# A change to a kernel

A Trainium2 kernel in raw Bass. Each change is traced through the code before it is run; then its result is given, and at the end why.

## The inputs

The reference program's inputs, by name, type and shape:

~~~text
L0_attn_a_x: float32 [8, 1024, 128]
L0_attn_a_Wqkv: float32 [384, 128]
L0_attn_a_bqkv: float32 [384]
L0_attn_a_gq: float32 [128]
L0_attn_a_gk: float32 [128]
L0_attn_a_Wout: float32 [128, 128]
L0_attn_a_bout: float32 [128]
L0_attn_a_gout: float32 [128]
L0_attn_b_time_decay: float32 [128]
L0_attn_b_time_first: float32 [128]
L0_attn_b_time_mix_k: float32 [1, 1, 128]
L0_attn_b_time_mix_v: float32 [1, 1, 128]
L0_attn_b_time_mix_r: float32 [1, 1, 128]
L0_attn_b_Wk: float32 [128, 128]
L0_attn_b_Wv: float32 [128, 128]
L0_attn_b_Wr: float32 [128, 128]
L0_attn_b_Wo: float32 [128, 128]
L0_ffn_Wr: float32 [8, 128]
L0_ffn_br: float32 [8]
L0_ffn_Wl1: float32 [8, 128, 512]
L0_ffn_bl1: float32 [8, 512]
L0_ffn_Wl2: float32 [8, 256, 128]
L0_ffn_bl2: float32 [8, 128]
L0_ffn_biases_N: float32 [8]
~~~

## The kernel

This version passes the check below. Parts that the changes do not touch are left out, as marked.

~~~python
from contextlib import ExitStack
import concourse.bass as bass
from concourse import mybir
F32 = mybir.dt.float32
F32R = mybir.dt.float32r
BF16 = mybir.dt.bfloat16
I32 = mybir.dt.int32
U32 = mybir.dt.uint32
ALU = mybir.AluOpType
ACT = mybir.ActivationFunctionType
AX = mybir.AxisListType
P = 128
BATCH, SEQ, D = 8, 1024, 128
TOKENS = BATCH * SEQ
TPC = 4
CHUNK = TPC * P
HALVES = SEQ // CHUNK
CHUNKS = TOKENS // CHUNK
TILES = TOKENS // P
HEADS, DH = 16, 8
NE, TOPK, HID = 8, 2, 256
# ... lines 22 to 24 left out
XPARTS = 2
XROWS = XPARTS * P
REGION = TOKENS + XROWS
STEP = 12
XTILES = -(-(TOKENS * TOPK // XROWS + NE - 1) // STEP) * STEP
SLOTS = 6
LOADED = XTILES
TILES_RUN = TOKENS * TOPK // XROWS + NE - 1
ROUNDS = XTILES // STEP
FINAL = TILES_RUN - (ROUNDS - 1) * STEP
# ... lines 35 to 37 left out
BT = HALVES * TPC
RING = 4
# ... lines 40 to 46 left out
K_IOTA = K_HEAD + HEADS
K_REGION = K_IOTA + NE
# ... lines 49 to 55 stand in the diff
    with ExitStack() as ctx:
        def sb(name, shape, dt=F32):
            return ctx.enter_context(nc.sbuf_tensor(name, shape, dt))
        def sem(name):
            return ctx.enter_context(nc.semaphore(name))
        def sem2(name):
            return [sem(f"{name}{c}") for c in range(HALVES)]
        def dram(name, shape, dt=F32):
            return nc.dram_tensor(name, shape, dt).ap()
        x1_dram = dram("x1_dram", [TOKENS, D])
        x3_dram = dram("x3_dram", [TOKENS, D])
# ... lines 67 to 69 left out
        k_sb = sb("k_sb", [P, K_ALL])
# ... lines 71 to 80 left out
        rope_c = sb("rope_c", [P, SEQ // P, 2 * D])
        rope_s = sb("rope_s", [P, SEQ // P, 2 * D])
# ... lines 83 to 87 left out
        ones_bf = sb("ones_bf", [P, P], BF16)
        tri_bf = sb("tri_bf", [P, P], BF16)
        ones8 = sb("ones8", [P, NE])
# ... lines 91 to 104 left out
        xin = halves("xin", [P, TPC, D])
        xold = halves("xold", [P, TPC, D])
        xmid = halves("xmid", [P, TPC, D])
        xsum = [xold, xmid]
# ... lines 109 to 111 left out
        stats = halves("stats", [P, TPC, 6])
        moment = halves("moment", [P, TPC, 2])
# ... lines 114 to 121 left out
        with nc.sbuf_tensor("rotated0", [P, TPC, 2 * D], F32) as rotated0, nc.sbuf_tensor("rotated1", [P, TPC, 2 * D], F32) as rotated1:
            rotated = [rotated0, rotated1]
        tile_up = [sb(f"tile_up{i}", [P, 2 * HID]) for i in range(WSLOTS)]
        rope2 = sb("rope2", [P, TPC, 2 * D])
        num = sb("num", [P, 1 + SEQ])
        den = sb("den", [P, 1 + SEQ])
        kf, onorm = ([a[:, 1 + c * CHUNK:1 + (c + 1) * CHUNK].rearrange("p (j d) -> p j d", d=D) for c in range(HALVES)]
                     for a in (num, den))
        out_squares = sb("out_squares", [P, TPC, D])
# ... lines 131 to 141 left out
        top_at = sb("top_at", [P, BT, 8], U32)
        top_f = sb("top_f", [P, BT, TOPK])
# ... lines 144 to 149 stand in the diff
        place_f = sb("place_f", [P, BT, TOPK])
        place_i = [sb(f"place_i{s}", [P, BT * TOPK], I32) for s in range(2)]
        score_all = sb("score_all", [P, TILES, NE])
        onehot_all = sb("onehot_all", [P, TILES, TOPK, NE])
# ... lines 154 to 177 stand in the diff
        result_row = [sb(f"result_row{i}", [P, XPARTS], I32) for i in range(SLOTS)]
# ... lines 179 to 185 stand in the diff
        y_num, y_den = (rope_c[:, i * TPC:(i + 1) * TPC, :].rearrange("p j n -> p (j n)") for i in range(2))
        y_b, e_r = (rope_s[:, i * TPC:(i + 1) * TPC, :].rearrange("p j n -> p (j n)") for i in range(2))
# ... lines 188 to 192 left out
        pair2 = lambda name, shape, dt: [sb(f"{name}{i}", shape, dt) for i in range(2)]
        xt = pair2("xt", [P, XROWS], F32)
# ... lines 195 to 204 stand in the diff
        tiles4 = lambda a: a.rearrange("p (j n) -> p j n", j=TPC)
        ps_half = [bank[0], bank[1]]
        ps_small = bank[2]
# ... lines 208 to 210 left out
        ps_den = [ps_turn[c][:, 0:TPC * HEADS].rearrange("p (j h) -> p j h", j=TPC) for c in range(HALVES)]
# ... lines 212 to 217 stand in the diff
        ps_r = pair(0)
        ps_turn3 = bank[3]
        ps_k, ps_v = pair(4), pair(6)
        consts_in, weights_in, rope_in, experts_in = sem("consts_in"), sem("weights_in"), sem("rope_in"), sem("experts_in")
        bias_in, split_out, rows_in, rows_zero = sem("bias_in"), sem("split_out"), sem("rows_in"), sem("rows_zero")
        dve_step, act_step, place_step = sem("dve_step"), sem("act_step"), sem("place_step")
        setup_done, split_done = sem("setup_done"), sem("split_done")
        x_loaded, xold_loaded, x_stored = sem2("x_loaded"), sem2("xold_loaded"), sem2("x_stored")
        var_ready, rstd_ready, h_ready, h_turned, ht_ready = (
            sem2("var_ready"), sem2("rstd_ready"), sem2("h_ready"), sem2("h_turned"), sem2("ht_ready"))
# ... lines 228 to 236 left out
        score_ready, member_ready, rank_ready = sem("score_ready"), sem("member_ready"), sem("rank_ready")
        place_ready = sem("place_ready")
        queued = [sem2(f"queued{s}_") for s in range(2)]
# ... lines 240 to 245 stand in the diff
        tile_up_in = [sem(f"tile_up_in{i}") for i in range(WSLOTS)]
        xtile_turned, up_ready, silu_ready, gated_ready = (
            sem("xtile_turned"), sem("up_ready"), sem("silu_ready"), sem("gated_ready"))
        y_ready, ytile_ready = sem("y_ready"), sem("ytile_ready")
        y_stored = [sem(f"y_stored{i}") for i in range(SLOTS)]
        results_in, place_taken = sem2("results_in"), sem("place_taken")
        gates_ready, gate_taken, weighted, first_added, xsum_ready = (
            sem("gates_ready"), sem("gate_taken"), sem2("weighted"), sem2("first_added"), sem2("xsum_ready"))
        k_ready, v_ready, r_ready = sem("k_ready"), sem("v_ready"), sem("r_ready")
        past_ex, gap_ready, now_ex, er_ready = sem("past_ex"), sem("gap_ready"), sem("now_ex"), sem("er_ready")
        clamped, den_ready, root_ready, inverted = sem("clamped"), sem("den_ready"), sem("root_ready"), sem("inverted")
        ev_ready = sem("ev_ready")
# ... lines 258 to 265 stand in the diff
        FIRST, SECOND = 0, 1
# ... lines 267 to 274 left out
        LAST = ROUNDS - 1
        GATED_FIRST, YTILE_FIRST = 1, 2
        def done(f, t):
            return t + (1 + f * TILES_RUN)
        def uses(slots, at):
# ... lines 280 to 285 stand in the diff
        ROPE = [(cos_sb, cosine), (sin_sb, sine), (gqk_sb[:], g_qk), (gqks_sb[:], g_qk_swapped)]
# ... lines 287 to 291 left out
        def _(sp):
# ... lines 293 to 302 left out
            def load_results(chunk, dst, loaded):
                rows_of = result_dram[bass.ds(chunk * (CHUNK * TOPK), CHUNK * TOPK), :]
                sp.dma_start(dst.rearrange("p (j k) d -> p j k d", k=TOPK),
                             rows_of.rearrange("(j p k) d -> p j k d", p=P, k=TOPK)).then_inc(loaded, 16)
# ... lines 307 to 315 left out
            def experts(f):
# ... lines 317 to 322 left out
                def load(t, i):
                    row = sp.value_load(tile_row[0:1, bass.ds(t, 1)], min_val=0, max_val=NE * REGION - XROWS)
                    sp.dma_start(xtile[i][:], queue_dram[bass.ds(row, XROWS), :].rearrange("(h p) w -> p h w", p=P)).then_inc(xtile_in[i], 16)
                for t in range(SLOTS):
                    load(t, t)
# ... lines 328 to 343 stand in the diff
                    sp.dma_start(xold[c][:], rows(x, m * HALVES + c)).then_inc(xold_loaded[c], 16)
            for c in range(HALVES):
                sp.wait_ge(h_ready[c], 1)
                sp.dma_start(xin[c][:], rows(x, HALVES + c)).then_inc(x_loaded[c], 16)
            with sp.Fori(1, BATCH - 1) as m:
                for c in range(HALVES):
                    sp.wait_ge(h_ready[c], m + 1)
                    sp.dma_start(xin[c][:], rows(x, m * HALVES + (HALVES + c))).then_inc(x_loaded[c], 16)
                next_residual(m)
            next_residual(BATCH - 1)
            for c in range(HALVES):
                store(c, BATCH, x1_dram, BATCH - 1)
# ... lines 356 to 370 stand in the diff
                load_sums(b + 2)
            for b in range(BATCH - 2, BATCH + 1):
# ... lines 373 to 397 stand in the diff
                slot = at % SPACERS
# ... lines 399 to 404 left out
            def scatter(m, s):
                pool.wait_ge(place_ready, m)
                pool.sem_inc(place_taken, 1)
                for c in range(HALVES):
                    for j in range(TPC):
                        for k in range(TOPK):
                            at = (c * TPC + j) * TOPK + k
# ... lines 412 to 415 left out
            def experts(f):
                def step(n, i, count):
# ... lines 418 to 450 left out
            def combine(c, b, s):
                pool.wait_ge(x_loaded[c], b * 16 + 16 * BATCH)
                pool.wait_ge(weighted[c], b)
                y = back_x[c].rearrange("p (j k) d -> p j k d", k=TOPK)
                total = xsum[s][c]
                nc.gpsimd.tensor_tensor(total[:], xin[c][:], y[:, :, 0, :], ALU.add).then_inc(first_added[c], 1)
                pool.wait_ge(first_added[c], b)
                nc.gpsimd.tensor_tensor(total[:], total[:], y[:, :, 1, :], ALU.add).then_inc(xsum_ready[c], 1)
            def sums(b, s):
                for c in range(HALVES):
# ... lines 461 to 469 stand in the diff
                scatter(n * 2 + (1 + BATCH), 1)
# ... lines 471 to 477 left out
        def _(act):
            step = [0]
            def begin():
                act.sem_clear(act_step)
                step[0] = 0
            def settle(ins):
                step[0] += 1
                ins.then_inc(act_step, 1)
                act.wait_ge(act_step, step[0])
# ... lines 487 to 559 left out
            def plan(f):
                if f == FIRST:
                    act.wait_ge(weights_in, 16 * len(WEIGHTS))
# ... lines 563 to 568 stand in the diff
                    act.wait_ge(up_ready, done(f, t))
# ... lines 570 to 577 left out
                def steps(n, left):
                    first = n * STEP
                    e = read(mybir.EngineType.Activation, tile_expert[0:1, bass.ds(first + 2 + WSLOTS, min(STEP, left - 2 - WSLOTS))], NE - 1)
                    for i in range(min(STEP, left)):
                        if i + 2 < left:
                            silu_up(first + i + 2, i + 2)
                        if i + 2 + WSLOTS < left:
# ... lines 585 to 590 stand in the diff
                    weights(t, e[t])
# ... lines 592 to 596 left out
                    empty_x(t + 2, t + 2)
# ... lines 598 to 623 stand in the diff
                for c in range(HALVES):
                    normalise(c, scale_ready, b, xsum[s], rstd, shift, hmix, h_ready)
            def sequence(c, b):
                act.wait_ge(h_turned[c], b + BATCH)
                nc.scalar.activation(hseq[:, 1 + c * CHUNK:1 + (c + 1) * CHUNK], ps_turn3, ACT.Copy).then_inc(ht_ready[c], 1)
# ... lines 629 to 690 left out
            attention(BATCH - 1, BATCH, None)
# ... lines 692 to 703 stand in the diff
            with act.Fori(0, 2) as n:
# ... lines 705 to 710 left out
# ... lines 711 to 719 stand in the diff
# ... lines 720 to 775 left out
            def attention(done, turned, ahead, s=0):
                both = range(HALVES)
# ... lines 778 to 805 left out
                if done is not None:
# ... lines 807 to 813 stand in the diff
# ... lines 814 to 837 left out
                def steps(n, left):
                    e = read(mybir.EngineType.PE, tile_expert[0:1, bass.ds(n * STEP, STEP)], NE - 1)
                    for i in range(min(STEP, left)):
                        if i + 2 < left:
                            up(n, i + 2)
                        if i + 4 < left:
                            turn_x(n, i + 4)
                        down(n, i, e[i])
# ... lines 846 to 917 left out
            experts(FIRST)
# ... lines 919 to 924 stand in the diff
            with pe.Fori(0, 2) as n:
# ... lines 926 to 937 left out
        def _(dve):
            step = [0]
            def begin():
                dve.sem_clear(dve_step)
                step[0] = 0
# ... lines 943 to 948 left out
            def settle(ins):
                need(mark(ins))
# ... lines 951 to 960 left out
            def moments(src, stats, moment, ready):
                counted = []
                for c in both:
                    for j in range(TPC):
                        last = nc.vector.bn_stats(stats[c][:, j, :], src[c][:, j, :])
                    counted.append(mark(last))
                for c in both:
                    need(counted[c])
                    for j in range(TPC):
                        last = nc.vector.bn_aggr(moment[c][:, j, :], stats[c][:, j, :])
                    last.then_inc(ready[c], 1)
# ... lines 972 to 975 left out
            def scales_in(m):
                scales(m, moment, rstd_ready, rstd, shift, scale_ready)
# ... lines 978 to 992 left out
            def choose(m, f, s, before=0):
                at = m * BT - (1 + f * BATCH) * BT
# ... lines 995 to 1012 left out
                nc.vector.tensor_tensor(member[:], onehot[:, :, 0, :], onehot[:, :, 1, :], ALU.add).then_inc(member_ready, 1)
# ... lines 1014 to 1024 stand in the diff
                nc.vector.tensor_reduce(place_f[:], picked[:], AX.X, ALU.add).then_inc(place_step, 1)
                dve.wait_ge(place_step, m * PLACE_STEPS)
                nc.vector.tensor_copy(place_i[s][:], place_f[:].rearrange("p j k -> p (j k)")).then_inc(place_ready, 1)
# ... lines 1028 to 1055 stand in the diff
                if f == FIRST:
# ... lines 1057 to 1060 left out
                settle(nc.vector.tensor_reduce(gate_w[:], big, AX.X, ALU.add))
# ... lines 1062 to 1067 stand in the diff
                    dve.wait_ge(xtile_in[slot], loaded(f, n, SLOTS, i))
                    dve.wait_ge(y_stored[slot], stored_before(f, n, i))
# ... lines 1070 to 1073 left out
                def gate(n, i):
# ... lines 1075 to 1079 left out
                def add_bias(n, i, e):
                    dve.wait_ge(y_ready, done(f, n * STEP + i))
# ... lines 1082 to 1097 stand in the diff
                    take_bias(t, e[t])
                for t in range(3):
# ... lines 1100 to 1108 stand in the diff
                nc.vector.tensor_tensor(rotated[c][:], qkv[c][:, :, 0:2 * D], rope_c[:, at, :], ALU.mult)
# ... lines 1110 to 1143 left out
            def attention(done, turned, ahead, s=0, before=0):
# ... lines 1145 to 1156 left out
                if turned is not None:
                    dve.wait_ge(vk_ready, turned)
                    nc.vector.tensor_tensor(state[:, 0:D], ps_vk[:, 0:D], k_sb[:, K_BLOCK:K_BLOCK + P], ALU.mult)
                    nc.vector.tensor_scalar(state[:, D:RES_W], k_sb[:, K_HEAD:K_HEAD + HEADS], ps_vk[:, D:D + 1], None, ALU.mult).then_inc(state_ready, 1)
                if ahead is not None:
                    rotate(0, ahead)
# ... lines 1163 to 1173 stand in the diff
                return mark(nc.vector.tensor_tensor_scan(top[:, after], w_sb[:].to_broadcast([P, SEQ]), ps_k, top[:, 0:1], ALU.add, ALU.max))
            def gaps(row, scanned):
                need(scanned)
                nc.vector.tensor_tensor(gap, ps_k, top[:, before], ALU.subtract).then_inc(gap_ready, 1)
# ... lines 1178 to 1203 left out
            def mixing(b, s, before, routed=True, ahead=True, two_ahead=True):
# ... lines 1205 to 1219 left out
                for c in both:
# ... lines 1221 to 1227 stand in the diff
            for c in both:
                dve.wait_ge(x_loaded[c], 16)
# ... lines 1230 to 1257 left out
            for c in range(HALVES):
# ... lines 1259 to 1264 stand in the diff
            attention(None, 1, 2)
# ... lines 1266 to 1270 left out
            attention(BATCH, None, None, 0, BATCH // 2 - 1)
# ... lines 1272 to 1279 stand in the diff
            with dve.Fori(0, 2) as n:
# ... lines 1281 to 1284 left out
            mixing(8, 0, 7, ahead=False, two_ahead=False)
# ... lines 1286 to 1307 stand in the diff
    from concourse.bass_utils import run_bass_kernel_spmd
# ... lines 1309 to 1313 left out
    at = lambda name: a["L0_attn_a_" + name]
# ... lines 1315 to 1322 left out
    consts = np.zeros((P, K_ALL), np.float32)
# ... lines 1324 to 1327 left out
    consts[:, K_HEAD:K_HEAD + HEADS] = feature[:, None] // DH == np.arange(HEADS)[None, :]
# ... lines 1329 to 1335 stand in the diff
    arrays = {
# ... lines 1337 to 1358 left out
~~~

## The check

Each version is built for the chip and then run in the instruction-level simulator with its race detector on. The run must end, and the outputs must be finite and agree with the reference within bounds. A version can fail by a data race, a semaphore race, a deadlock, NaN or inf, wrong values, a read of memory that it has not written, or a refusal by the build. The simulator fills memory that was never written with NaN and refuses most reads of bytes that still belong to an earlier tile.

## Change 1, to the kernel above

~~~diff
--- before.py
+++ after.py
@@ -49,7 +49,11 @@
 K_PART = K_REGION + NE
 K_TILE = K_PART + 1
 K_TOKEN = K_TILE + LOADED
-K_ALL = K_TOKEN + TILES
+GROUPS = BATCH * NE
+K_BAND = K_TOKEN + TILES
+K_JUMP = K_BAND + GROUPS
+K_NEXT = K_JUMP + GROUPS
+K_ALL = K_NEXT + P
 V_DECAY, V_FIRST, V_MIXK, V_MIXV, V_MIXR = range(5)
 def program(nc, x, cosine, sine, consts, w_qkv, w_out, g_qk, g_qk_swapped, g_out, bias_cols, w_router,
             router_rows, w_up, w_down, up_bias, down_bias, channel, w_k, w_v, w_r, w_o, out):
@@ -144,6 +148,7 @@
         onehot = sb("onehot", [P, BT, TOPK, NE])
         member = sb("member", [P, BT, NE], BF16)
         seen = sb("seen", [P, NE], BF16)
+        seen_by = sb("seen_by", [P, GROUPS], BF16)
         seen_new = sb("seen_new", [P, NE])
         place8 = sb("place8", [P, BT, NE])
         picked = sb("picked", [P, BT, TOPK, NE])
@@ -154,24 +159,23 @@
         flat = lambda a: a[:].rearrange("p j n -> p (j n)")
         big = flat(rope2).rearrange("p (t k e) -> p t k e", k=TOPK, e=NE)
         small_a = squares[:].rearrange("p a j n -> p (a j n)")[:, 0:TILES * NE].rearrange("p (t e) -> p t e", e=NE)
-        past, past_j = (flat(rotated[i])[:, 0:(NE - 1) * LOADED].rearrange("p (e t) -> p e t", e=NE - 1) for i in range(2))
         cos_sb, sin_sb = (flat(rotated[i]).rearrange("p (t d) -> p t d", d=D) for i in range(2))
         top_all = sb("top_all", [P, TILES])
         gate_w = sb("gate_w", [P, TILES, TOPK])
         gate_sum = sb("gate_sum", [P, TILES])
         gate_all = sb("gate_all", [P, TILES, TOPK])
         count = sb("count", [P, NE])
-        count_i = sb("count_i", [P, NE], I32)
-        ntile_i = sb("ntile_i", [P, NE], I32)
-        ntile = sb("ntile", [P, NE])
-        cum = sb("cum", [P, NE])
-        cum_rows = sb("cum_rows", [P, NE])
-        jump = sb("jump", [P, NE])
+        group_i = sb("group_i", [GROUPS, 1], I32)
+        started_i = sb("started_i", [GROUPS, 1], I32)
+        started = sb("started", [GROUPS, 1])
+        ends = sb("ends", [GROUPS, 2])
+        past = sb("past", [GROUPS, LOADED])
+        jump = sb("jump", [GROUPS, P])
         tail_f = sb("tail_f", [P, NE])
         tail_i = sb("tail_i", [P, NE], I32)
         last_row = sb("last_row", [P, 1])
         expert_all = sb("expert_all", [P, LOADED])
-        row_f, row_g = (out_squares[:].rearrange("p j n -> p (j n)")[0:1, i * LOADED:(i + 1) * LOADED] for i in range(2))
+        row_g = sb("row_g", [1, LOADED])
         tile_row = sb("tile_row", [1, LOADED], I32)
         tile_expert = sb("tile_expert", [1, LOADED], I32)
         xtile = [sb(f"xtile{i}", [P, XPARTS, ROW_W]) for i in range(SLOTS)]
@@ -179,7 +183,6 @@
         ytile = [sb(f"ytile{i}", [P, XPARTS, D]) for i in range(SLOTS)]
         back_x = [qkv[c][:].rearrange("p j n -> p (j n)")[:, 0:TPC * TOPK * D].rearrange("p (m d) -> p m d", d=D) for c in range(HALVES)]
         gate = sb("gate", [P, BT * TOPK])
-        gate4 = sb("gate4", [P, RING * TPC * TOPK])
         final_out = xold + xmid
         hseq = sb("hseq", [P, 1 + SEQ])
         top = sb("top", [P, 1 + SEQ])
@@ -195,10 +198,8 @@
         gated = [sb(f"gated{i}", [P, HCH, XROWS]) for i in range(GSLOTS)]
         tile_bias = [sb(f"tile_bias{i}", [P, 2 * HCH]) for i in range(STEP)]
         expo = sb("expo", [P, 4, SEQ])
-        final_x = ([a.rearrange("p (j d) -> p j d", d=D) for t in (rope_c, rope_s) for a in
-                    (t[:].rearrange("p j n -> p (j n)")[:, i * CHUNK:(i + 1) * CHUNK] for i in range(TPC))]
-                   + [a[:, 1 + i * CHUNK:1 + (i + 1) * CHUNK].rearrange("p (j d) -> p j d", d=D)
-                      for a in (hseq, top, num, den) for i in range(HALVES)])
+        final_x = [rope_c[:].rearrange("p j n -> p (j n)")[:, i * CHUNK:(i + 1) * CHUNK].rearrange("p (j d) -> p j d", d=D)
+                   for i in range(RING)]
         final_y = back_x + [expo[:, i, :].rearrange("p (m d) -> p m d", d=D) for i in range(2)]
         banks = ctx.enter_context(nc.psum_tensor("banks", [P, 8, CHUNK], F32))
         bank = [banks[:, i, :] for i in range(8)]
@@ -212,6 +213,10 @@
         ps_score = ps_small[:, 0:BT * NE].rearrange("p (j e) -> p j e", e=NE)
         ps_rank = ps_small[:, 64:64 + BT * NE].rearrange("p (j e) -> p j e", e=NE)
         ps_count = ps_small[:, 128:128 + NE]
+        ps_group = ps_small[0:GROUPS, 136:137]
+        ps_ends = ps_small[0:GROUPS - 1, 144:146]
+        ps_row = ps_small[:, 160:160 + LOADED]
+        ps_expert = ps_small[:, 256:256 + LOADED]
         ps_up = [banks[:, 2 * i:2 * i + 2, :].rearrange("p a (h n) -> p (a h) n", n=XROWS) for i in range(2)]
         ps_xt, ps_y = ([a[:, 0:XROWS] for a in bank[i:i + 2]] for i in (4, 6))
         pair = lambda i: banks[:, i:i + 2, :].rearrange("p a n -> p (a n)")
@@ -240,6 +245,7 @@
         seen_ready, count_ready, tail_ready, tails_queued = (
             sem("seen_ready"), sem("count_ready"), sem("tail_ready"), sem("tails_queued"))
         spaced = sem("spaced")
+        started_ready, ends_ready, past_ready, entries_ready = sem("started_ready"), sem("ends_ready"), sem("past_ready"), sem("entries_ready")
         table_ready, gate_in, gate_exp = sem("table_ready"), sem("gate_in"), sem("gate_exp")
         xtile_in = [sem(f"xtile_in{i}") for i in range(SLOTS)]
         xt_ready, bias_ready = sem("xt_ready"), sem("bias_ready")
@@ -258,8 +264,7 @@
         summed = sem2("summed")
         rwkv_ready, mixed_ready = sem2("rwkv_ready"), sem2("mixed_ready")
         final_in, out_stored = ([sem(f"{name}{i}") for i in range(RING)] for name in ("final_in", "out_stored"))
-        final_x_in = sem("final_x_in")
-        final_weighted, final_first, final_ready = sem("final_weighted"), sem("final_first"), sem("final_ready")
+        final_ready = sem("final_ready")
         block = ctx.enter_context(nc.Block())
         def rows(dram_ap, chunk):
             return dram_ap[bass.ds(chunk * CHUNK, CHUNK), :].rearrange("(j p) d -> p j d", p=P)
@@ -280,6 +285,9 @@
             return -(-(TILES_RUN - at % slots) // slots)
         def loaded(f, n, slots, at):
             return n * (16 * (STEP // slots)) + 16 * (f * uses(slots, at) + at // slots + 1)
+        def needed(m):
+            return m * NE + (NE - 1)
+        FIRST_USES, SECOND_USES, FINAL_FIRST = 6, 2, 1
         def stored_before(f, n, at):
             return n * (16 * XPARTS * (STEP // SLOTS)) + 16 * (XPARTS * (f * uses(SLOTS, at) + at // SLOTS) + 1)
         FIRST_USED = [(k_sb[:], consts), (wqkv_sb[:], w_qkv)]
@@ -328,16 +336,64 @@
                 def reload(n, i):
                     sp.wait_ge(gated_ready, done(f, n * STEP + i) + GATED_FIRST)
                     load(n * STEP + (i + SLOTS), i % SLOTS)
-                with sp.Fori(0, LAST) as n:
-                    for i in range(STEP):
-                        reload(n, i)
-                for i in range(FINAL - SLOTS):
-                    reload(LAST, i)
-                for i in range(SLOTS):
-                    sp.wait_ge(y_stored[i], 16 * (XPARTS * uses(SLOTS, i) * (f + 1) + 1))
+                def landed(n, tiles):
+                    for i in range(SLOTS):
+                        sp.wait_ge(y_stored[i], n * (16 * XPARTS * (STEP // SLOTS)) + 16 * (XPARTS * (f * uses(SLOTS, i) + -(-(tiles - i) // SLOTS)) + 1))
                 if f == FIRST:
+                    with sp.Fori(0, LAST) as n:
+                        for i in range(STEP):
+                            reload(n, i)
+                    landed(0, needed(1))
                     for c in range(HALVES):
                         load_results(c, back_x[c], results_in[c])
+                    for i in range(FINAL - SLOTS):
+                        reload(LAST, i)
+                    landed(0, needed(2))
+                    load_sums(1)
+                    landed(0, TILES_RUN)
+                else:
+                    for i in range(STEP):
+                        reload(0, i)
+                    for n in range(1, LAST):
+                        for i in range(STEP):
+                            reload(n, i)
+                            if i == STEP // 2:
+                                landed(n, needed(1) - STEP)
+                                load_final(n, 0)
+                        store_final(n, 0, n)
+                    load_final(LAST, 0)
+                    for i in range(FINAL - SLOTS):
+                        reload(LAST, i)
+                        if i == 2:
+                            landed(0, needed(6))
+                            load_final(6, 2)
+                    store_final(5, 0, 5)
+                    landed(0, needed(7))
+                    load_final(7, 0)
+                    store_final(6, 2, 6)
+                    load_final_x(8, 2)
+                    landed(0, TILES_RUN)
+                    load_final_y(8, 2)
+                    store_final(7, 0, 7)
+                    store_final(8, 2, 8)
+            def load_final_x(m, i):
+                for c in range(HALVES):
+                    sp.dma_start(final_x[i + c], rows(x3_dram, m * HALVES + (c - HALVES))).then_inc(final_in[i + c], 16)
+            def load_final_y(m, i):
+                for c in range(HALVES):
+                    load_results(m * HALVES + (c - HALVES), final_y[i + c], final_in[i + c])
+            def load_final(m, i):
+                load_final_x(m, i)
+                load_final_y(m, i)
+            def store_final(m, i, count):
+                for c in range(HALVES):
+                    sp.wait_ge(final_ready, FINAL_FIRST + count * HALVES + (c + 1 - HALVES))
+                    sp.dma_start(rows(out, m * HALVES + (c - HALVES)), final_out[i + c][:]).then_inc(out_stored[i + c], 16)
+            def load_sums(m):
+                for c in range(HALVES):
+                    sp.wait_ge(xsum_ready[c], m)
+                    sp.dma_start(xin[c][:], rows(x1_dram, m * HALVES + c)).then_inc(x_loaded[c], 16)
+                    load_results(m * HALVES + c, back_x[c], results_in[c])
             def next_residual(m):
                 for c in range(HALVES):
                     store(c, m, x1_dram, m - 1)
@@ -356,15 +412,9 @@
                 sp.wait_ge(x_stored[c], 16 * (BATCH + 1))
                 sp.dma_start(xin[c][:], rows(x1_dram, c)).then_inc(x_loaded[c], 16)
             experts(FIRST)
-            def load_sums(m):
-                for c in range(HALVES):
-                    sp.wait_ge(xsum_ready[c], m)
-                    sp.dma_start(xin[c][:], rows(x1_dram, m * HALVES + c)).then_inc(x_loaded[c], 16)
-                    load_results(m * HALVES + c, back_x[c], results_in[c])
             def store_sums(b):
                 for c in range(HALVES):
                     store(c, b + BATCH, x3_dram, b - 1)
-            load_sums(1)
             load_sums(2)
             with sp.Fori(1, BATCH - 2) as b:
                 store_sums(b)
@@ -373,25 +423,10 @@
                 store_sums(b)
             for c in range(HALVES):
                 sp.wait_ge(x_stored[c], 16 * (2 * BATCH + 1))
-            for chunk in range(CHUNKS):
-                sp.dma_start(final_x[chunk], rows(x3_dram, chunk)).then_inc(final_x_in, 16)
             experts(SECOND)
-            def load_final(i, chunk):
-                load_results(chunk, final_y[i], final_in[i])
-            def store_final(i, chunk):
-                sp.dma_start(rows(out, chunk), final_out[i][:]).then_inc(out_stored[i], 16)
-            for i in range(RING):
-                load_final(i, i)
-            with sp.Fori(1, CHUNKS // RING) as n:
-                for i in range(RING):
-                    sp.wait_ge(final_ready, n * RING + (i + 1 - RING))
-                    load_final(i, n * RING + i)
-                    store_final(i, n * RING + (i - RING))
-            for i in range(RING):
-                sp.wait_ge(final_ready, CHUNKS - RING + i + 1)
-                store_final(i, CHUNKS - RING + i)
-            for i in range(RING):
-                sp.wait_ge(out_stored[i], 16 * (CHUNKS // RING + 1))
+            for i in range(HALVES):
+                sp.wait_ge(out_stored[i], 16 * (FIRST_USES + 1))
+                sp.wait_ge(out_stored[HALVES + i], 16 * (SECOND_USES + 1))
         @block.gpsimd
         def _(pool):
             def space(at, count):
@@ -461,9 +496,6 @@
                     pool.wait_ge(summed[c], b - 2)
                     pool.sem_inc(place_taken, 1)
                     combine(c, b, s)
-            for b in (1, 2):
-                for c in range(HALVES):
-                    combine(c, b, b % 2)
             sums(3, 1)
             with pool.Fori(0, 2) as n:
                 sums(n * 2 + 4, 0)
@@ -563,6 +595,21 @@
                     nc.scalar.activation(exp_decay[:], ch_sb[:, V_DECAY:V_DECAY + 1], ACT.Exp)
                 act.wait_ge(gate_in, f + 1)
                 nc.scalar.activation(small_a, small_a, ACT.Exp).then_inc(gate_exp, 1)
+            def take_gates(m):
+                nc.scalar.activation(gate[:].rearrange("p (j k) -> p j k", k=TOPK),
+                                     gate_all[:, bass.ds(m * BT - BT, BT), :], ACT.Copy).then_inc(gate_taken, 1)
+                act.wait_ge(gate_taken, m)
+            def weigh(c, m):
+                act.wait_ge(results_in[c], m * 16)
+                for at in range(TPC * TOPK):
+                    col = c * TPC * TOPK + at
+                    last = nc.scalar.activation(back_x[c][:, at, :], back_x[c][:, at, :], ACT.Copy, scale=gate[:, col:col + 1])
+                last.then_inc(weighted[c], 1)
+            def weight(m):
+                take_gates(m)
+                for c in range(HALVES):
+                    weigh(c, m)
+                act.wait_ge(weighted[HALVES - 1], m)
             def experts(f):
                 def silu_up(t, i):
                     act.wait_ge(bias_ready, done(f, t))
@@ -585,6 +632,19 @@
                             weights(i + 2 + WSLOTS, e[i])
                         if i + 4 < left:
                             empty_x(first + i + 4, i + 4)
+                        if left == FINAL and f == FIRST:
+                            if i == 1:
+                                act.wait_ge(gates_ready, 1)
+                                take_gates(1)
+                            if i in (1, 2):
+                                weigh(i - 1, 1)
+                            if i == 6:
+                                act.wait_ge(weighted[HALVES - 1], 1)
+                                take_gates(2)
+                            if i in (6, 7):
+                                weigh(i - 6, 2)
+                            if i == 7:
+                                act.wait_ge(weighted[HALVES - 1], 2)
                 act.wait_ge(table_ready, f + 1)
                 e = read(mybir.EngineType.Activation, tile_expert[0:1, 0:2 + WSLOTS], NE - 1)
                 for t in range(WSLOTS):
@@ -598,26 +658,6 @@
                 with act.Fori(0, LAST) as n:
                     steps(n, 2 * STEP)
                 steps(LAST, FINAL)
-            def weigh(y, g, done, first=0, step=1):
-                for at in range(first, TPC * TOPK, step):
-                    last = nc.scalar.activation(y[:, at, :], y[:, at, :], ACT.Copy, scale=g[:, at:at + 1])
-                last.then_inc(done, 1)
-            def weight(m):
-                nc.scalar.activation(gate[:].rearrange("p (j k) -> p j k", k=TOPK),
-                                     gate_all[:, bass.ds(m * BT - BT, BT), :], ACT.Copy).then_inc(gate_taken, 1)
-                act.wait_ge(gate_taken, m)
-                for c in range(HALVES):
-                    act.wait_ge(results_in[c], m * 16)
-                    weigh(back_x[c], gate[:, c * TPC * TOPK:(c + 1) * TPC * TOPK], weighted[c])
-                act.wait_ge(weighted[HALVES - 1], m)
-            def weight_final(n):
-                nc.scalar.activation(gate4[:].rearrange("p (j k) -> p j k", k=TOPK),
-                                     gate_all[:, bass.ds(n * (RING * TPC) - RING * TPC, RING * TPC), :], ACT.Copy).then_inc(gate_taken, 1)
-                act.wait_ge(gate_taken, n + BATCH)
-                for i in range(RING):
-                    act.wait_ge(final_in[i], n * 16)
-                    weigh(final_y[i], gate4[:, i * TPC * TOPK:(i + 1) * TPC * TOPK], final_weighted, 1, TOPK)
-                act.wait_ge(final_weighted, n * RING)
             def normalise_in(b, s):
                 for c in range(HALVES):
                     inverse_deviations(c, b + BATCH, var_ready, moment, rstd, rstd_ready)
@@ -692,12 +732,9 @@
             attention(BATCH, None, None)
             plan(FIRST)
             experts(FIRST)
-            act.wait_ge(gates_ready, 1)
-            weight(1)
             normalise_in(1, 1)
             for c in range(HALVES):
                 sequence(c, 1)
-            weight(2)
             clamp_past(1)
             exponentials(1)
             mixing(1, 1, None, routed=False)
@@ -711,9 +748,6 @@
             route(8, 0, 7, lambda c: None)
             plan(SECOND)
             experts(SECOND)
-            act.wait_ge(gates_ready, 2)
-            with act.Fori(1, CHUNKS // RING + 1) as n:
-                weight_final(n)
         @block.tensor
         def _(pe):
             def turn(dst, src):
@@ -807,7 +841,14 @@
                     ranks(done)
             def plan(f):
                 pe.wait_ge(seen_ready, (f + 1) * BATCH)
+                nc.tensor.matmul(ps_group, seen_by[:], ones_bf[:, 0:1], start=True, stop=True)
                 nc.tensor.matmul(ps_count, ones_bf[:], seen[:], start=True, stop=True).then_inc(count_ready, 1)
+                pe.wait_ge(started_ready, f + 1)
+                nc.tensor.matmul(ps_ends[:, 0:1], k_sb[0:GROUPS, K_BAND:K_BAND + GROUPS - 1], started[:], start=True, stop=True)
+                nc.tensor.matmul(ps_ends[:, 1:2], k_sb[0:GROUPS, K_JUMP:K_JUMP + GROUPS - 1], started[:], start=True, stop=True).then_inc(ends_ready, 1)
+                pe.wait_ge(past_ready, f + 1)
+                nc.tensor.matmul(ps_row, jump[0:GROUPS - 1, :], past[0:GROUPS - 1, :], start=True, stop=True)
+                nc.tensor.matmul(ps_expert, k_sb[0:GROUPS - 1, K_NEXT:K_NEXT + P], past[0:GROUPS - 1, :], start=True, stop=True).then_inc(entries_ready, 1)
             def experts(f):
                 def up(n, i):
                     t = n * STEP + i
@@ -919,6 +960,7 @@
             turn_in(BATCH + 1)
             keys(0, 1)
             keys(1, 1).then_inc(k_ready, 1)
+            pe.wait_ge(ytile_ready, done(FIRST, TILES_RUN - 1) + YTILE_FIRST)
             project(ps_v, 1).then_inc(v_ready, 1)
             project(ps_r, 2).then_inc(r_ready, 1)
             mixing(1, 1, routed=False)
@@ -1014,11 +1056,13 @@
                 for c in both:
                     nc.vector.tensor_copy(hffn[s][c][:, :, D + 1], top_f[:, c * TPC:(c + 1) * TPC, 1])
                 nc.vector.tensor_copy(onehot_all[:, bass.ds(at, BT), :, :], onehot[:])
-            def place(m, s):
+            def place(m, f, s):
+                at = m * NE - (1 + f * BATCH) * NE
                 dve.wait_ge(rank_ready, m)
                 nc.vector.tensor_reduce(seen_new[:], member[:].rearrange("p j e -> p e j"), AX.X, ALU.add)
                 nc.vector.tensor_tensor(place8[:], ps_rank, k_sb[:, None, K_REGION:K_REGION + NE].to_broadcast([P, BT, NE]), ALU.add).then_inc(place_step, 1)
                 dve.wait_ge(place_step, m * PLACE_STEPS - 2)
+                nc.vector.tensor_tensor(seen_by[:, bass.ds(at, NE)], seen[:], seen_new[:], ALU.add)
                 nc.vector.tensor_tensor(seen[:], seen[:], seen_new[:], ALU.add).then_inc(seen_ready, 1)
                 nc.vector.tensor_tensor(picked[:], onehot[:], place8[:, :, None, :].to_broadcast([P, BT, TOPK, NE]), ALU.mult).then_inc(place_step, 1)
                 dve.wait_ge(place_step, m * PLACE_STEPS - 1)
@@ -1028,28 +1072,25 @@
             def plan(f):
                 begin()
                 dve.wait_ge(count_ready, f + 1)
-                settle(nc.vector.tensor_copy(count[:], ps_count))
+                nc.vector.tensor_copy(count[:], ps_count)
+                settle(nc.vector.tensor_scalar(group_i[:], ps_group, float(XROWS - 1), None, ALU.add))
+                settle(nc.vector.tensor_scalar(started_i[:], group_i[:], XROWS.bit_length() - 1, None, ALU.arith_shift_right))
+                nc.vector.tensor_copy(started[:], started_i[:]).then_inc(started_ready, 1)
                 nc.vector.memset(seen[:], 0.0)
-                nc.vector.tensor_scalar(tail_f[:], count[:], k_sb[:, K_PART:K_PART + 1], None, ALU.add)
-                settle(nc.vector.tensor_scalar(count_i[:], count[:], float(XROWS - 1), None, ALU.add))
-                nc.vector.tensor_tensor(tail_f[:], tail_f[:], k_sb[:, K_REGION:K_REGION + NE], ALU.add)
-                settle(nc.vector.tensor_scalar(ntile_i[:], count_i[:], XROWS.bit_length() - 1, None, ALU.arith_shift_right))
+                settle(nc.vector.tensor_scalar(tail_f[:], count[:], k_sb[:, K_PART:K_PART + 1], None, ALU.add))
+                settle(nc.vector.tensor_tensor(tail_f[:], tail_f[:], k_sb[:, K_REGION:K_REGION + NE], ALU.add))
                 nc.vector.tensor_copy(tail_i[:], tail_f[:]).then_inc(tail_ready, 1)
-                settle(nc.vector.tensor_copy(ntile[:], ntile_i[:]))
-                settle(nc.vector.tensor_tensor_scan(cum[:], ones8[:], ntile[:], 0.0, ALU.mult, ALU.add))
-                nc.vector.tensor_scalar(cum_rows[:], cum[:], float(XROWS), None, ALU.mult)
-                nc.vector.tensor_scalar(jump[:], ntile[:], -float(XROWS), float(REGION), ALU.mult, ALU.add)
-                settle(nc.vector.tensor_scalar(last_row[:], count[:, NE - 1:NE], float((NE - 1) * REGION), None, ALU.add))
-                tile_at = k_sb[:, K_TILE:K_TILE + LOADED]
-                shape = [P, NE - 1, LOADED]
-                settle(nc.vector.tensor_tensor(past, tile_at[:, None, :].to_broadcast(shape),
-                                               cum_rows[:, 0:NE - 1, None].to_broadcast(shape), ALU.is_ge))
-                settle(nc.vector.tensor_tensor(past_j[0:1], past[0:1], jump[0:1, 0:NE - 1, None].to_broadcast([1, NE - 1, LOADED]), ALU.mult))
-                nc.vector.tensor_reduce(expert_all[:], past.rearrange("p e t -> p t e"), AX.X, ALU.add)
-                settle(nc.vector.tensor_reduce(row_f, past_j[0:1].rearrange("p e t -> p t e"), AX.X, ALU.add))
-                nc.vector.tensor_copy(tile_expert[:], expert_all[0:1, :])
-                settle(nc.vector.tensor_tensor(row_g, row_f, tile_at[0:1], ALU.add))
-                nc.vector.tensor_scalar(tile_row[:], row_g, last_row[0:1, :], None, ALU.min).then_inc(table_ready, 1)
+                nc.vector.tensor_scalar(last_row[:], count[:, NE - 1:NE], float((NE - 1) * REGION), None, ALU.add)
+                dve.wait_ge(ends_ready, f + 1)
+                settle(nc.vector.tensor_copy(ends[0:GROUPS - 1, :], ps_ends))
+                nc.vector.tensor_scalar(past[0:GROUPS - 1, :], k_sb[0:GROUPS - 1, K_TILE:K_TILE + LOADED], ends[0:GROUPS - 1, 0:1], None, ALU.is_ge)
+                nc.vector.tensor_scalar(jump[0:GROUPS - 1, :], k_sb[0:GROUPS - 1, K_NEXT:K_NEXT + P], float(REGION // XROWS), ends[0:GROUPS - 1, 1:2],
+                                        ALU.mult, ALU.add).then_inc(past_ready, 1)
+                dve.wait_ge(entries_ready, f + 1)
+                settle(nc.vector.tensor_tensor(row_g[:], ps_row[0:1, :], k_sb[0:1, K_TILE:K_TILE + LOADED], ALU.add))
+                nc.vector.tensor_copy(tile_expert[:], ps_expert[0:1, :])
+                nc.vector.tensor_copy(expert_all[:], ps_expert)
+                nc.vector.tensor_scalar(tile_row[:], row_g[:], float(XROWS), last_row[0:1, :], ALU.mult, ALU.min).then_inc(table_ready, 1)
                 settle(nc.vector.tensor_reduce(top_all[:], score_all[:], AX.X, ALU.max))
                 nc.vector.tensor_tensor(small_a, score_all[:], top_all[:, :, None].to_broadcast([P, TILES, NE]), ALU.subtract).then_inc(gate_in, 1)
                 dve.wait_ge(gate_exp, f + 1)
@@ -1062,6 +1103,33 @@
                 settle(nc.vector.tensor_tensor(gate_sum[:], gate_w[:, :, 0], gate_w[:, :, 1], ALU.add))
                 settle(nc.vector.reciprocal(gate_sum[:], gate_sum[:]))
                 nc.vector.tensor_tensor(gate_all[:], gate_w[:], gate_sum[:, :, None].to_broadcast([P, TILES, TOPK]), ALU.mult).then_inc(gates_ready, 1)
+            def combine(c, b, s):
+                dve.wait_ge(x_loaded[c], b * 16 + 16 * BATCH)
+                dve.wait_ge(weighted[c], b)
+                y = back_x[c].rearrange("p (j k) d -> p j k d", k=TOPK)
+                total = xsum[s][c]
+                nc.vector.tensor_tensor(total[:], xin[c][:], y[:, :, 0, :], ALU.add).then_inc(first_added[c], 1)
+                dve.wait_ge(first_added[c], b)
+                nc.vector.tensor_tensor(total[:], total[:], y[:, :, 1, :], ALU.add).then_inc(xsum_ready[c], 1)
+            def way_in_moments(b, s):
+                for c in both:
+                    dve.wait_ge(xsum_ready[c], b)
+                moments(xsum[s], stats, moment, var_ready)
+            def final_sums(m, c, i, use):
+                if c == 0:
+                    dve.wait_ge(final_ready, m * HALVES + (FINAL_FIRST - HALVES))
+                    settle(nc.vector.tensor_copy(gate[:].rearrange("p (j k) -> p j k", k=TOPK), gate_all[:, bass.ds(m * BT - BT, BT), :]))
+                y = final_y[i].rearrange("p (j k) d -> p j k d", k=TOPK)
+                dve.wait_ge(out_stored[i], use * 16)
+                dve.wait_ge(final_in[i], use * 32)
+                for k in range(TOPK):
+                    for j in range(TPC):
+                        col = (c * TPC + j) * TOPK + k
+                        last = nc.vector.scalar_tensor_tensor(final_out[i][:, j, :], y[:, j, k, :], gate[:, col:col + 1],
+                                                              (final_out if k else final_x)[i][:, j, :], ALU.mult, ALU.add)
+                    if k == 0:
+                        settle(last)
+                last.then_inc(final_ready, 1)
             def experts(f):
                 def place_rows(n, i):
                     slot = i % SLOTS
@@ -1082,16 +1150,32 @@
                     dve.wait_ge(y_stored[i % SLOTS], stored_before(f, n, i))
                     nc.vector.tensor_tensor(ytile[i % SLOTS][:], ps_y[i % 2].rearrange("p (h d) -> p h d", d=D),
                                             down_bias_sb[:, bass.ds(e * D, D)][:, None, :].to_broadcast([P, XPARTS, D]), ALU.add).then_inc(ytile_ready, 1)
-                def steps(n, left):
+                def steps(n, left, batch=None):
                     e = read(mybir.EngineType.DVE, tile_expert[0:1, bass.ds(n * STEP, min(STEP + 4, left))], NE - 1)
                     for i in range(min(STEP, left)):
                         if i + 2 < left:
                             gate(n, i + 2)
+                        if left == FINAL and f == FIRST and i == FINAL - 1:
+                            scales_in(BATCH + 1)
                         add_bias(n, i, e[i])
                         if i + 3 < left:
                             place_rows(n, i + 3)
                         if i + 4 < left:
                             take_bias(i + 4, e[i + 4])
+                        if left == FINAL and f == FIRST:
+                            if i in (2, 3):
+                                combine(i - 2, 1, 1)
+                            if i == 4:
+                                way_in_moments(1, 1)
+                            if i in (7, 8):
+                                combine(i - 7, 2, 0)
+                        elif left == FINAL:
+                            if i in (2, 3):
+                                final_sums(5, i - 2, i - 2, 5)
+                            if i in (5, 6):
+                                final_sums(6, i - 5, HALVES + i - 5, 1)
+                        elif batch is not None and i + HALVES >= STEP:
+                            final_sums(batch, i + HALVES - STEP, i + HALVES - STEP, batch)
                 dve.wait_ge(table_ready, f + 1)
                 e = read(mybir.EngineType.DVE, tile_expert[0:1, 0:4], NE - 1)
                 for t in range(4):
@@ -1100,9 +1184,20 @@
                     place_rows(0, t)
                 for t in range(2):
                     gate(0, t)
-                with dve.Fori(0, LAST) as n:
-                    steps(n, 2 * STEP)
+                if f == FIRST:
+                    with dve.Fori(0, LAST) as n:
+                        steps(n, 2 * STEP)
+                else:
+                    steps(0, 2 * STEP)
+                    with dve.Fori(1, LAST) as n:
+                        begin()
+                        steps(n, 2 * STEP, n)
                 steps(LAST, FINAL)
+                if f == SECOND:
+                    for c in both:
+                        final_sums(7, c, c, 6)
+                    for c in both:
+                        final_sums(8, c, HALVES + c, 2)
             def rotate(c, m):
                 dve.wait_ge(qkv_taken, m * BT + ((c + 1) * TPC - BT))
                 at = slice(c * TPC, (c + 1) * TPC)
@@ -1163,11 +1258,7 @@
                 if done is not None:
                     choose(done, FIRST, s)
                     begin()
-                    place(done, s)
-            def way_in_moments(b, s):
-                for c in both:
-                    dve.wait_ge(xsum_ready[c], b)
-                moments(xsum[s], stats, moment, var_ready)
+                    place(done, FIRST, s)
             before, after = slice(0, SEQ), slice(1, 1 + SEQ)
             def maxima(row):
                 dve.wait_ge(k_ready, row)
@@ -1221,7 +1312,7 @@
                     dve.wait_ge(xres_ready[c], b + BATCH)
                 moments(xres, stats2, moment2, var2_ready)
                 if routed:
-                    place(b + (BATCH - 1), 1 - s)
+                    place(b + (BATCH - 1), SECOND, 1 - s)
                 if two_ahead:
                     way_in_moments(b + 2, s)
             begin()
@@ -1259,6 +1350,7 @@
                 dve.sem_inc(x_stored[c], 16)
             for i in range(RING):
                 dve.sem_inc(out_stored[i], 16)
+            dve.sem_inc(final_ready, FINAL_FIRST)
             dve.sem_inc(gated_ready, GATED_FIRST)
             dve.sem_inc(ytile_ready, YTILE_FIRST)
             begin()
@@ -1272,8 +1364,6 @@
             plan(FIRST)
             experts(FIRST)
             begin()
-            way_in_moments(1, 1)
-            scales_in(BATCH + 1)
             gaps(1, maxima(1))
             way_in_moments(2, 0)
             mixing(1, 1, None, routed=False)
@@ -1286,22 +1376,9 @@
             begin()
             scales_for_experts(2 * BATCH)
             choose(2 * BATCH, SECOND, 0, 7)
-            place(2 * BATCH, 0)
+            place(2 * BATCH, SECOND, 0)
             plan(SECOND)
             experts(SECOND)
-            dve.wait_ge(final_x_in, 16 * CHUNKS)
-            for chunk in range(CHUNKS):
-                n, i = divmod(chunk, RING)
-                y = final_y[i].rearrange("p (j k) d -> p j k d", k=TOPK)
-                dve.wait_ge(out_stored[i], (n + 1) * 16)
-                dve.wait_ge(final_in[i], (n + 1) * 16)
-                for j in range(TPC):
-                    last = nc.vector.scalar_tensor_tensor(final_out[i][:, j, :], y[:, j, 0, :], gate_all[:, chunk * TPC + j, 0:1],
-                                                          final_x[chunk][:, j, :], ALU.mult, ALU.add)
-                last.then_inc(final_first, 1)
-                dve.wait_ge(final_first, chunk + 1)
-                dve.wait_ge(final_weighted, chunk + 1)
-                nc.vector.tensor_tensor(final_out[i][:], final_out[i][:], y[:, :, 1, :], ALU.add).then_inc(final_ready, 1)
 def kernel(**inputs):
     import numpy as np
     import concourse.bacc as bacc
@@ -1329,7 +1406,11 @@
     consts[:, K_IOTA:K_IOTA + NE] = np.arange(NE)
     consts[:, K_REGION:K_REGION + NE] = np.arange(NE) * REGION
     consts[:, K_PART] = part
-    consts[:, K_TILE:K_TILE + LOADED] = np.arange(LOADED) * XROWS
+    consts[:, K_TILE:K_TILE + LOADED] = np.arange(LOADED)
+    group, other = np.arange(GROUPS)[None, :], np.arange(GROUPS)[:, None]
+    consts[:GROUPS, K_BAND:K_BAND + GROUPS] = (other <= group) & (other > group - NE)
+    consts[:GROUPS, K_JUMP:K_JUMP + GROUPS] = (other == group - (NE - 1)) * 1.0 - (other == group) * 1.0
+    consts[:GROUPS, K_NEXT:K_NEXT + P] = np.where(np.arange(GROUPS) % NE == NE - 1, 1 - NE, 1)[:, None]
     consts[:, K_TOKEN:K_TOKEN + TILES] = (np.arange(TILES)[None, :] * P + part[:, None]) * TOPK
     swap = lambda g: g.reshape(-1, 2)[:, ::-1].reshape(-1)
     biases = np.concatenate([at("bqkv"), at("bout")])
~~~

### Trace

1. Hunks in order.
   - Constants: `GROUPS` = 64, three new column ranges in `k_sb`, `K_ALL` + 256.
   - Buffers: `seen_by`, `group_i`, `started_i`, `started`, `ends`, `past`, `jump`, `row_g` come in. `gate4`, `cum` and others go. `final_x` shrinks to `rope_c`.
   - PSUM: four ranges in `bank[2]`. New semaphores: `started_ready` to `entries_ready`. `final_x_in`, `final_weighted` and `final_first` go.
   - SP: `landed`, early `load_sums(1)`, final loads and stores inside `experts(SECOND)`.
   - Pool: combines of batches 1 and 2 leave.
   - ACT: `weigh` moves into the last round of FIRST; `weight_final` goes.
   - PE: new `plan` matmuls and a `ytile_ready` wait.
   - DVE: `seen_by`, new `plan`, `combine`, `final_sums`.
   - Host: `K_TILE` becomes a plain index; band, jump and next matrices.

2. Sizes: `TILES_RUN` = 64 + 7 = 71, `XTILES` = 72, `ROUNDS` = 6, `LAST` = 5, `FINAL` = 11, `REGION // XROWS` = 33. The `K_ALL` growth is 1 KiB; `jump`, `past`, `row_g` and `seen_by` add about 1.2 KiB, less the removed buffers. Most allocations are left out, so the total cannot be formed.

3. Is the new tile order right? `seen_by` column 8b+e holds `seen + seen_new`, the cumulative count through batch b, read before `seen` is updated. Its index is `m * NE - (1 + f * BATCH) * NE`: m=1 gives 0, m=8 gives 56, and with f=1 m=9 gives 0. Values stay at most 1024 tokens × 8 / 128 = 64 per partition, exact in bf16. `started` = ceil(cum/256). The band sums eight groups ending at g, which is the total of tiles started after group g. The change of row offset from g to g+1 should be 33·next + started[g-7] − started[g]; `K_JUMP` has +1 at other = group−7 and −1 at group, and `jump` multiplies `K_NEXT` by 33 and adds it. At e=7 the next is −7. These match, and the sums of small integers give row and expert. The clamp to `last_row` touches only tiles past expert 7's rows.

4. Is `needed(m)` enough? Batches to m hold 2048m entries = 8m tiles; eight roundings add less than 8, so at most 8m+7. `needed(8)` = 71. Closed.

5. `plan` in `bank[2]`: columns 128–135, 136, 144–145, 160–231, 256–327 are disjoint, and each matmul is a group of its own, so `start=True` clearing bits costs nothing. Could PE and DVE collide in the bank? `started_ready` follows both DVE reads; DVE next reads PSUM after `ends_ready`; the `ps_ends` copy is settled before `past_ready`; the last reads follow `entries_ready`. `up` later writes banks 2 and 3, but ACT's `empty_x` work waits `table_ready`, raised by the DVE instruction after the PSUM reads. Operands are fp32 with fp32, or bf16 with bf16, K = 63, 64 or 128, all at partition 0. Only one PSUM input per Vector instruction.

6. Reads after writes in DVE `plan`: `count` precedes a settled op; `started_i` and `tail_f` are settled; `last_row` precedes the settled `ends` copy; `row_g` is settled. `past` and `jump` are read by PE after the increment on the later of them. The Trainium skill warns that a Vector read after write needs a semaphore, and each pair has one.

7. `landed` counts: `y_stored` starts with 16 and gains 32 per use. For tiles=3, n=1, slot 0 waits 64 + 16(2(12+1)+1) = 496, after 15 SECOND-phase tiles. Slot 5: −(−(−2)//6) gives 0 further uses. For 55, slot 0 has 10 uses. Another use of a slot cannot fill an earlier count, because DVE waits `stored_before` before rewriting `ytile`.

8. FIRST, last round. SP passes reload(4,11) on gated tile 59, which DVE does in round 4. It then loads batch 1. ACT at i=1 weighs c=0, DVE combines at i=2; ACT i=2, DVE i=3. ACT i=2 first needs `empty_x(66)`: tile 66 comes from reload(LAST,0), waiting only for gated 60. `load_sums(1)` waits gated 64 (DVE i=2), then `xsum_ready` 1 (i=2, 3). ACT i=6 needs that load and `empty_x(70)`, loaded on gated 64. DVE i=7, 8 follows ACT i=6, 7. No cycle. `take_gates(2)` overwrites `gate` after `weighted[1]` reaches 1.

9. Does `scales_in(BATCH + 1)` at i=10 hang? It needs ACT's `rstd_ready`, produced after ACT leaves `experts`. ACT's last dependence is `silu_up(70)` at i=8; it needs neither `add_bias(10)` nor y of tile 70. `var_ready` came at i=4. It resolves. The inside of `scales` is left out, so whether a mark is pending at the following `begin()` cannot be read.

10. PSUM after FIRST: `ps_v` is banks 6 and 7, still read by `add_bias` of tile 70. PE waits 71 + 2 = 73; DVE gives 2 + 71 = 73. `ps_k` banks 4 and 5 were read by ACT before its `h_ready`. Bank 3 was read by `gate` before `scales_in`, so `turn_in` is behind it.

11. Two engines on `xsum_ready` and `first_added`: Pool's b=3 combine needs `x_loaded` from `load_sums(2)`, which waits `xsum_ready` 2 from DVE, and DVE waited its own `first_added`. Ordered.

12. SECOND, slots. Slots 0 and 1 serve batches 1–5 and 7: six uses. Slots 2 and 3 serve 6 and 8: two. `final_in` gains 32 per use, matched by `use * 32`. Store of batch n, c=0 waits 2n; increments so far are 1 + 2(n−1) + 1 = 2n. End waits 112 and 48 match with the initial 16.

13. SECOND, trips. n=1: SP after reload(1,6) waits for 15 tiles, loads; DVE uses it at i=10, 11. n=4 waits for 51. Batch 5 is loaded with no wait of its own; needed(5) = 47 ≤ 51, covered. Batch 6 waits 55 at i=2, used at DVE i=5, 6; batch 7 waits 63; batch 8 waits 71 for y only. SP blocked in `store_final(n)` waits for DVE i=11, whose tile 14 was already reloaded at i=8. `begin()` heads each loop trip, three settles per trip, and the count continues consistently afterwards.

14. Buffers: `rope_c` is 2048 columns = 4 × 512. Its `y_num` and `y_den` users finish before `plan(SECOND)` as far as printed. `gate` is overwritten by DVE only after `final_ready` shows the previous batch done. `final_out` k=1 follows a settled k=0.

15. Could the DRAM reads of `result_dram` race with later scatters? By step 4, rows of batch m are written only by tiles already landed; later tiles write other rows. A detector that judged a scatter as the whole tensor would object, but no printed line says that.

16. Forecast: no certain fault. The riskiest access is the early `load_results`, closed by `landed(0, needed(m))` and its bound. The remainder is unseen space, the inside of `scales` and the detector's view of scatters. The version is expected to pass.

Verdict before the run: it passes the check (chance of passing: 77 in 100).

### Result

The version passed the check.

## Why change 1 passed

A near version failed with a data race:

~~~text
RaceCondition: Single-core race (core 0)
WRITE(gate) without proper synchronization with prior op READ(gate) which is DVE instruction #2385, but this WRITE is only synchronized with DVE instructions through #2384.
Prior Instruction I-10709 : DVE TensorScalarPtr wait:S[dve_step]>=6 out=[dt.float32@xold1_set:[[512, 128], [1, 128]]] in=[dt.float32@qkv1_set+128:[[1540, 128], [1, 128]], dt.float32@gate_set+9:[[16, 128], [1, 1]], dt.float32@xold1_set:[[512, 128], [1, 128]]] op0=AluOpType.mult reverse0=False op1=AluOpType.add reverse1=False apply_transpose=False is_tensor_scalar_addr=False is_scalar_tensor_tensor=True is_tensor_tensor_scan=False negate_second_output=False 
[cut]
~~~

From that version to this one:

~~~diff
--- before.py
+++ after.py
@@ -288,5 +288,5 @@
         def needed(m):
             return m * NE + (NE - 1)
-        FIRST_USES, SECOND_USES = 6, 2
+        FIRST_USES, SECOND_USES, FINAL_FIRST = 6, 2, 1
         def stored_before(f, n, at):
             return n * (16 * XPARTS * (STEP // SLOTS)) + 16 * (XPARTS * (f * uses(SLOTS, at) + at // SLOTS) + 1)
@@ -355,5 +355,5 @@
                     for i in range(STEP):
                         reload(0, i)
-                    with sp.Fori(1, LAST) as n:
+                    for n in range(1, LAST):
                         for i in range(STEP):
                             reload(n, i)
@@ -388,5 +388,5 @@
             def store_final(m, i, count):
                 for c in range(HALVES):
-                    sp.wait_ge(final_ready, count * HALVES + (c + 1 - HALVES))
+                    sp.wait_ge(final_ready, FINAL_FIRST + count * HALVES + (c + 1 - HALVES))
                     sp.dma_start(rows(out, m * HALVES + (c - HALVES)), final_out[i + c][:]).then_inc(out_stored[i + c], 16)
             def load_sums(m):
@@ -1118,4 +1118,5 @@
             def final_sums(m, c, i, use):
                 if c == 0:
+                    dve.wait_ge(final_ready, m * HALVES + (FINAL_FIRST - HALVES))
                     settle(nc.vector.tensor_copy(gate[:].rearrange("p (j k) -> p j k", k=TOPK), gate_all[:, bass.ds(m * BT - BT, BT), :]))
                 y = final_y[i].rearrange("p (j k) d -> p j k d", k=TOPK)
@@ -1350,4 +1351,5 @@
             for i in range(RING):
                 dve.sem_inc(out_stored[i], 16)
+            dve.sem_inc(final_ready, FINAL_FIRST)
             dve.sem_inc(gated_ready, GATED_FIRST)
             dve.sem_inc(ytile_ready, YTILE_FIRST)
~~~

The easiest place to break was reuse of the single `gate` buffer in `final_sums`. Vector copies batch m's gates into it, and the last reads of the previous batch (c = 1, k = 1) have no `settle` after them, only `last.then_inc(final_ready, 1)`. The new `dve.wait_ge(final_ready, m * HALVES + (FINAL_FIRST - HALVES))` orders the overwrite: the count starts at 1, so m = 1 waits for 1, m = 2 for 3 and m = 6 for 11, which is reached only when both halves of batch 5 are done.

The near version lacked that wait. Its message names a read at `gate_set+9`, column (4 + 0)·2 + 1, writing `xold1` after `dve_step>=6`. Three settles come from trip n = 4 and three from batch 5, so this is likely batch 5's first k = 1 read in half 1, against batch 6's copy. The copy was ordered only through #2384, one instruction short of #2385.

The rule comes from the message: the copy into `gate` needs a wait or an explicit drain behind the earlier reads of `gate`, even on the same engine. The Trainium skill's Vector engine page measures stale reads after writes, not this write after read, so harm on a chip is not run.

The early result loads rest on `landed` and the bound 8m + 7.

The trace in hindsight. The forecast was right. Step 14 decided it: "`gate` is overwritten by DVE only after `final_ready` shows the previous batch done" is the order that the near version lacked, though the step quotes no wait value and step 16 ranked another access as riskiest. The recounts hold: 496 in step 7, 73 in step 10, 112 and 48 in step 12, and 51 against 47 in step 13. The pass settles, for the simulator, the doubts left open: the space total (step 2), the pending mark before `begin()` (step 9), and the detector's view of scatters beside early loads (step 15). Steps 2 and 9, and the `y_num` and `y_den` part of step 14, rested on left-out lines.

To carry over. When a small per-batch operand buffer is rewritten by the same Vector queue that reads it, check that the rewrite waits, directly or through another engine that has waited, on an increment carried by the last read of the previous batch or by a later Vector compute instruction, or that an explicit drain stands between, and not merely on one carried by the last settled instruction before that read.
